# A change to a kernel

A Trainium2 kernel in raw Bass for eight cores. Each change is traced through the code before it is run; then its result is given, and at the end why.

## The inputs

From the reference program:

~~~python
kernel_name = 'mk_adj_preln_d2_adj_r2_4b2689'
~~~

The reference program's inputs, by name, type and shape, before any split over the cores:

~~~text
x: float32 [4096, 128]
adj: float32 [4096, 4096]
L0_gnn_kernel: float32 [128, 128]
L0_gnn_bias: float32 [128]
L0_gnn_beta: float32 [4096]
L1_gnn_W_msg: float32 [128, 128]
L1_gnn_b_msg: float32 [128]
L1_gnn_W_q: float32 [128, 128]
L1_gnn_W_k: float32 [128, 128]
L1_gnn_gate_bias: float32 []
L1_gnn_W_upd: float32 [256, 128]
L1_gnn_b_upd: float32 [128]
L1_gnn_ln_gamma: float32 [128]
L1_gnn_ln_beta: float32 [128]
~~~

## The kernel

This version passes the check below. Parts that the changes do not touch are left out, as marked.

~~~python
import concourse.bass as bass
from concourse import mybir
from contextlib import ExitStack
CORES = 8
P = 128
N = 4096
F = 128
W = N // CORES
BLOCKS = N // W
CHUNKS = N // P
QUAD = W // P
QUADS = CHUNKS // QUAD
PAIR = 2
UNITS = CHUNKS // PAIR
RING = 5
TILE_RING = 5
LN_EPS = 1e-5
NATIVE = {0: range(UNITS), 1: (0,)}
LO_ON_VECTOR_GATED = (0, 3, 7, 11)
LO_ON_VECTOR = (3, 7, 11)
GROUP_START = [0, 4, 8, 12, 16, 24]
GROUP_SIZE = [4, 4, 4, 4, 8, 8]
GROUPS = len(GROUP_SIZE)
GROUP_MAX = max(GROUP_SIZE)
X_AFTER_QUAD = {0: (1, 2), 1: (3,), 2: (4,), 3: (5,)}
ROWS_AFTER_QUAD = 1
WEIGHTS_AFTER_QUAD = 9
GATED_FROM = 2
IN_STREAM = 6
F32 = mybir.dt.float32
F32R = mybir.dt.float32r
ALU = mybir.AluOpType
ACT = mybir.ActivationFunctionType
X_STATS_AT = {1: 3, 3: 4, 5: 5}
X_SHIFT_AT = {1: 2, 2: 3, 4: 4, 6: 5}
PE_G, ACT_G_HI, DVE_G_LO = 3, 7, 11
WARM_UP = 16
(PE_PROJECT, PE_TURN, PE_MESSAGE, PE_MSG_TURN, PE_OWN, PE_QUERY) = 1, 9, 11, 13, 14, 17
(ACT_SUMS, ACT_DEG, ACT_RELU, ACT_TURNED, ACT_MSG, ACT_MSG_OUT, ACT_OWN, ACT_Q_HI) = 3, 1, 11, 14, 16, 18, 19, 21
(DVE_DEG, DVE_RESIDUAL, DVE_SHIFT, DVE_MSGT_LO, DVE_Q_LO) = 1, 5, 7, 17, 20
POOL_RSTD = 7
DVE_OWN = 15
ACT_LOAD = 3
ACT_SQUARE = 7
PE_LOGITS = (3, 9)
ACT_SIGMOID = (8, 14)
DVE_GATE = (9, 14)
AGGREGATE = (11, 14)
FIRST_LATER = 1
def native(b, k):
    return k in NATIVE.get(b, ())
def epilogues(b, k):
    return [(e, k + (b - 1 - e) * UNITS) for e in (b - 2, b - 1) if e >= 0]
def gated(b):
    return b - GATED_FROM if GATED_FROM <= b < GATED_FROM + IN_STREAM else None
def gate_stage(b, k, places):
    x = gated(b)
    return [(x, pr) for pr in range(2)
            if x is not None and k == min(places[pr] + (FIRST_LATER if x == 0 else 0), UNITS - 1)]
SPLIT = [(b, k) for b in range(BLOCKS) for k in range(UNITS) if not native(b, k)]
NATIVES = [(b, k) for b in range(BLOCKS) for k in range(UNITS) if native(b, k)]
LO_VECTOR = [(b, k) for b, k in SPLIT if k in (LO_ON_VECTOR if gated(b) is None else LO_ON_VECTOR_GATED)]
LO_POOL = [u for u in SPLIT if u not in LO_VECTOR]
DEG_OPS = UNITS - 1
def gnn_kernel(nc, x, adj_t, weights, rows, cols, out):
    ctx = ExitStack()
    with ctx:
        def sb(name, shape, dt=F32):
            return ctx.enter_context(nc.sbuf_tensor(name, shape, dt))
        def pb(name, shape):
            return ctx.enter_context(nc.psum_tensor(name, shape, F32))
        def sem(name):
            return ctx.enter_context(nc.semaphore(name))
        adj = sb("adj", [P, RING, QUAD, W])
# ... lines 75 to 80 left out
        msg = sb("msg", [P, CHUNKS, F])
        msgt_hi = sb("msgt_hi", [P, N], F32R)
        msgt_lo = sb("msgt_lo", [P, N], F32R)
        q_hi = sb("q_hi", [P, W], F32R)
# ... lines 85 to 87 left out
        agg_sb = sb("agg_sb", [P, W])
        node_a = sb("node_a", [P, QUAD, F])
        node_b = sb("node_b", [P, W])
        msgt_f = sb("msgt_f", [P, W])
        w_sb = sb("w_sb", [P, 6, F])
        W0, WMSG, WU_H, WU_A, WQ_T, WK_T = (w_sb[:, k, :] for k in range(6))
        rows_sb = sb("rows_sb", [P, 4 * F + 1])
        BIAS0, B_UPD, GAMMA, BETA_LN = (rows_sb[:, k * F:(k + 1) * F] for k in range(4))
        GATE_BIAS = rows_sb[:, 4 * F:4 * F + 1]
        cols_sb = sb("cols_sb", [P, CHUNKS + 1])
        B_MSG = cols_sb[:, CHUNKS:CHUNKS + 1]
        g_hi = sb("g_hi", [P, F], F32R)
        g_lo = sb("g_lo", [P, F], F32R)
        ident = sb("ident", [P, P])
        ones = sb("ones", [P, 1])
        minus_half = sb("minus_half", [P, GROUP_MAX])
        eps = sb("eps", [P, GROUP_MAX])
        stats_sb = sb("stats_sb", [P, QUAD, 6])
        mean_var_sb = sb("mean_var_sb", [P, QUAD, 2])
        ve_sb = sb("ve_sb", [P, 3, QUAD])
        inv_deg = sb("inv_deg", [P, QUAD])
        LN_BLOCK = (stats_sb[:, :, :], mean_var_sb[:, :, :], ve_sb[:, 0, :], ve_sb[:, 1, :], ve_sb[:, 2, :])
        def ln_group(g):
            n = GROUP_SIZE[g]
            room = agg_sb[:, 11 * GROUP_START[g]:11 * (GROUP_START[g] + n)]
            return (room[:, 0:6 * n].rearrange("p (k s) -> p k s", s=6),
                    room[:, 6 * n:8 * n].rearrange("p (k s) -> p k s", s=2),
                    room[:, 8 * n:9 * n], room[:, 9 * n:10 * n], room[:, 10 * n:11 * n])
        agg_ps = pb("agg_ps", [P, 2, W])
# ... lines 117 to 119 left out
        scr = pb("scr", [P, W])
# ... lines 121 to 123 left out
        cols_landed = sem("cols_landed")
        adj_landed = [sem(f"adj_landed{r}") for r in range(RING)]
        gate_adj_landed = sem("gate_adj_landed")
        consts_ready = sem("consts_ready")
        ident_zeroed = sem("ident_zeroed")
        ident_ready = sem("ident_ready")
        bn_done = sem("bn_done")
        stats_ready = sem("stats_ready")
        eps_added = sem("eps_added")
        rstd_ready = sem("rstd_ready")
        shift_ready = sem("shift_ready")
        h_ready = sem("h_ready")
        h_hi_ready = sem("h_hi_ready")
        h_lo_ready = sem("h_lo_ready")
        bias_added = sem("bias_added")
        g_ready = sem("g_ready")
        g_hi_ready = sem("g_hi_ready")
        g_lo_ready = sem("g_lo_ready")
        diagonal_set = sem("diagonal_set")
        deg_added = sem("deg_added")
        deg_copied = sem("deg_copied")
        deg_done = sem("deg_done")
        last_degrees_ready = sem("last_degrees_ready")
        native_used = sem("native_used")
# ... lines 148 to 154 left out
        inv_ready = sem("inv_ready")
# ... lines 156 to 159 left out
        msgt_ready = sem("msgt_ready")
        msgt_copied = sem("msgt_copied")
        msgt_split = sem("msgt_split")
        msg_turned = sem("msg_turned")
        msg_ready = sem("msg_ready")
        own_updated = sem("own_updated")
# ... lines 166 to 181 left out
        def sub(ap, e):
            return ap[:, e * P:(e + 1) * P]
        def nodes(ap, b):
            return ap[:, b * QUAD:(b + 1) * QUAD, :]
        def block_cols(ap, b):
            return ap[:, b * W:(b + 1) * W]
        def by_chunk(ap):
            return ap.rearrange("p (a f) -> p a f", a=QUAD)
        def adj_unit(b, k):
            return adj[:, (b * QUADS + k // 2) % RING, k % 2 * PAIR:(k % 2 + 1) * PAIR, :]
        def gate_tile(x):
            if x < IN_STREAM:
                return gate_adj[:, :, :]
            return adj[:, (BLOCKS * QUADS + x - IN_STREAM) % RING, :, :]
        def gate_pair(x, pr):
            return gate_tile(x)[:, pr * PAIR:(pr + 1) * PAIR, :]
        def logits_of(m):
            return deg_ps if m >= 2 * IN_STREAM and m % 2 else logit_ps
        def half_cols(ap, half):
            return ap[:, half * W // 2:(half + 1) * W // 2]
        def half_nodes(ap, b, half):
            return ap[:, b * QUAD + half * PAIR:b * QUAD + (half + 1) * PAIR, :]
        def last_projected_half(half):
            return scr[:, 0:W // 2] if half == 0 else agg_ps[:, 1, 0:W // 2]
        def last_half(half):
            return agg_ps[:, half, 0:W // 2]
        def ln_half(half):
            pair = slice(half * PAIR, (half + 1) * PAIR)
            return (stats_sb[:, pair, :], mean_var_sb[:, pair, :], ve_sb[:, 0, pair], ve_sb[:, 1, pair],
                    ve_sb[:, 2, pair])
        def landed(eng, d):
            eng.wait_ge(adj_landed[d % RING], 16 * (d // RING + 1))
        def gate_tile_landed(eng, x):
            if x < IN_STREAM:
                eng.wait_ge(gate_adj_landed, 16 * (x + 1))
            else:
                landed(eng, BLOCKS * QUADS + x - IN_STREAM)
        def adj_ready(eng, b, k):
            landed(eng, b * QUADS + k // 2)
            if k // 2 == b:
                eng.wait_ge(diagonal_set, b + 1)
        def wait_lo(eng, unit):
            if unit in LO_POOL:
                eng.wait_ge(lo_pool_ready, LO_POOL.index(unit) + 1)
            else:
                eng.wait_ge(lo_vector_ready, LO_VECTOR.index(unit) + 1)
        def tile_slot(unit):
            return SPLIT.index(unit) % TILE_RING
        def tile_free(eng, unit):
            before = SPLIT.index(unit) - TILE_RING
            if before >= 0:
                eng.wait_ge(split_used, before + 1)
        def group_of(c):
            return max(g for g in range(GROUPS) if GROUP_START[g] <= c)
        def group_cols(ap, g):
            return ap[:, GROUP_START[g]:GROUP_START[g] + GROUP_SIZE[g], :]
        LAST = BLOCKS - 1
        LN_FIRST = GROUPS
        LN_END = LN_FIRST + BLOCKS + 1
        block = ctx.enter_context(nc.Block())
        @block.sync
        def _(sp):
            def tile_done(d):
                b, q = d // QUADS, d % QUADS
                for k in (2 * q, 2 * q + 1):
                    if native(b, k):
                        sp.wait_ge(native_used, NATIVES.index((b, k)) + 1)
                    else:
                        wait_lo(sp, (b, k))
                sp.wait_ge(deg_added, b * DEG_OPS + 2 * q + 1)
            def load(d, b, q):
                if d >= RING:
                    tile_done(d - RING)
                sp.dma_start(adj[:, d % RING, :, :], adj_t[b, q]).then_inc(adj_landed[d % RING], 16)
            def load_x(g):
                sp.dma_start(group_cols(x1, g), group_cols(x, g)).then_inc(x_landed[g], 16)
            load_x(0)
            for d in range(BLOCKS * QUADS):
                load(d, d // QUADS, d % QUADS)
                for g in X_AFTER_QUAD.get(d, ()):
                    load_x(g)
                if d == ROWS_AFTER_QUAD:
                    sp.dma_start(rows_sb[:, :], rows.partition_broadcast(P)).then_inc(rows_landed, 16)
                if d == WEIGHTS_AFTER_QUAD:
                    sp.dma_start(w_sb[:, :, :], weights).then_inc(w_landed, 16)
            for x_tail in range(IN_STREAM, BLOCKS):
                load(BLOCKS * QUADS + x_tail - IN_STREAM, 0, x_tail)
            for half in range(2):
                sp.wait_ge(out_ready, half + 1)
                sp.dma_start(half_cols(out, half), half_nodes(node_a, 0, half).rearrange("p a f -> p (a f)")).then_inc(
                    out_stored, 16)
            sp.wait_ge(out_stored, 32)
        @block.tensor
        def _(pe):
            def split_products(dst, w_hi, w_lo, m_hi, m_lo, start, stop, before_lo=None):
                pe.matmul(dst, w_hi, m_hi, start=start, stop=False)
                pe.matmul(dst, w_lo, m_hi, start=False, stop=False)
                if before_lo is not None:
                    before_lo()
                return pe.matmul(dst, w_hi, m_lo, start=False, stop=stop)
            def neighbour_sums(b, k):
                dst = agg_ps[:, b % 2, :]
                if k == 0 and b >= 2:
                    pe.wait_ge(msg_ready, b - 1)
                unit = (b, k)
                for i in range(PAIR):
                    c = k * PAIR + i
                    start, stop = c == 0, c == CHUNKS - 1
                    if native(b, k):
                        if i == 0:
                            adj_ready(pe, b, k)
                            pe.wait_ge(h_ready, group_of(c) + 1)
                        mm = pe.matmul(dst, msg[:, c, :], adj_unit(b, k)[:, i, :], start=start, stop=stop)
                    else:
                        if i == 0:
                            if b == 1:
                                pe.wait_ge(h_lo_ready, group_of(c) + 1)
                            pe.wait_ge(hi_ready, SPLIT.index(unit) + 1)
                        s = tile_slot(unit)
                        mm = split_products(dst, h_hi[:, c, :], h_lo[:, c, :], tile_hi[:, s, i, :], tile_lo[:, s, i, :],
                                            start, stop, (lambda: wait_lo(pe, unit)) if i == 0 else None)
                mm.then_inc(native_used if native(b, k) else split_used, 1)
            def project(e):
                spare = agg_ps[:, e % 2, :]
                pe.wait_ge(sums_copied, e + 1)
                pe.wait_ge(deg_done, e + 1)
                if e == 0:
                    pe.wait_ge(w_landed, 16)
                else:
                    pe.wait_ge(msgt_copied, 2 * e)
                for a in range(QUAD):
                    pe.matmul(spare[:, a:a + 1], sub(deg_sb, a), ones[:, 0:1], start=True, stop=True)
                for a in range(QUAD):
                    mm = pe.matmul(sub(scr, a), sub(agg_sb, a), W0, start=True, stop=True)
                mm.then_inc(projected, 1)
            def turn(e):
                pe.wait_ge(h2_ready, e + 1)
                for a in range(QUAD):
                    mm = pe.transpose(sub(agg_ps[:, e % 2, :], a), node_a[:, a, :], ident[:, :])
                mm.then_inc(h2_turned, 1)
            def message(e):
                pe.wait_ge(h2t_ready, e + 1)
                pe.matmul(scr[:, :], WMSG, node_b[:, :], start=True, stop=True).then_inc(msgt_ready, 1)
# ... lines 325 to 329 left out
            def own_update():
                pe.wait_ge(h2t_ready, 1)
                for a in range(QUAD):
                    mm = pe.matmul(sub(logit_ps[:, 1, :], a), sub(node_b, a), WU_H, start=True, stop=True)
                mm.then_inc(own_updated, 1)
            def query():
                pe.wait_ge(g_lo_ready, 1)
                pe.wait_ge(msgt_split, 1)
                split_products(logit_ps[:, 0, :], g_hi[:, :], g_lo[:, :], block_cols(msgt_hi, 0),
                               block_cols(msgt_lo, 0), True, True).then_inc(q_ready, 1)
# ... lines 340 to 356 left out
            def aggregate(x, pr, parts=(0, 1)):
# ... lines 358 to 363 left out
                if parts[-1] == PAIR - 1:
                    mm.then_inc(pair_used, 1)
            def last_degrees():
                pe.wait_ge(deg_done, BLOCKS)
                pe.wait_ge(msg_ready, LAST)
                for a in range(QUAD):
                    mm = pe.matmul(agg_ps[:, 0, a:a + 1], sub(deg_sb, a), ones[:, 0:1], start=True, stop=True)
                mm.then_inc(last_degrees_ready, 1)
            def last_project(half):
                pe.wait_ge(sums_copied, BLOCKS + half)
                if half == 0:
                    pe.wait_ge(msgt_copied, 2 * LAST)
                else:
                    pe.wait_ge(sums_copied, BLOCKS + 1)
                for i in range(PAIR):
                    mm = pe.matmul(sub(last_projected_half(half), i), sub(agg_sb, half * PAIR + i), W0, start=True,
                                   stop=True)
                mm.then_inc(projected, 1)
            def last_turn(half):
                pe.wait_ge(h2_ready, BLOCKS + half)
                for i in range(PAIR):
                    mm = pe.transpose(sub(last_half(half), i), node_a[:, half * PAIR + i, :], ident[:, :])
                mm.then_inc(h2_turned, 1)
            def last_message(half):
                pe.wait_ge(h2t_ready, BLOCKS + half)
                pe.matmul(last_half(half), WMSG, half_cols(node_b, half), start=True,
                          stop=True).then_inc(msgt_ready, 1)
# ... lines 391 to 395 left out
            def epilogue(e, k):
                if k == PE_PROJECT:
                    project(e)
                if k == PE_TURN:
                    turn(e)
                if k == PE_MESSAGE:
                    message(e)
                if k == PE_MSG_TURN:
                    message_turn(e)
                if k == PE_OWN and e == 0:
                    own_update()
                if k == PE_QUERY and e == 0:
                    query()
            pe.wait_ge(consts_ready, 3)
            pe.wait_ge(ident_ready, 1)
            for _ in range(WARM_UP):
                pe.matmul(scr[:, 0:P], ident[:, :], ident[:, :], start=True, stop=True)
            for b in range(BLOCKS):
                for k in range(UNITS):
                    neighbour_sums(b, k)
                    if b == 1 and k == PE_G:
                        pe.matmul(logit_ps[:, 0, 0:F], WQ_T, WK_T, start=True, stop=True).then_inc(g_ready, 1)
                    for e, place in epilogues(b, k):
                        epilogue(e, place)
# ... lines 420 to 449 left out
        def _(act):
# ... lines 451 to 455 left out
            def h_group(g):
                _, _, _, rstd, shift = ln_group(g)
                act.wait_ge(shift_ready, g + 1)
                for n in range(GROUP_SIZE[g]):
                    c = GROUP_START[g] + n
                    i = act.activation(msg[:, c, :], x1[:, c, :], ACT.Relu, bias=shift[:, n:n + 1],
                                       scale=rstd[:, n:n + 1])
                i.then_inc(h_ready, 1)
            def h_part_hi(g):
                act.wait_ge(h_ready, g + 1)
                act.activation(group_cols(h_hi, g), group_cols(msg, g), ACT.Copy).then_inc(h_hi_ready, 1)
            def adj_hi(b, k):
                unit = (b, k)
                if native(b, k):
                    return
                adj_ready(act, b, k)
                tile_free(act, unit)
                act.activation(tile_hi[:, tile_slot(unit), :, :], adj_unit(b, k), ACT.Copy).then_inc(hi_ready, 1)
            def copy_degrees(e):
                act.wait_ge(deg_added, (e + 1) * DEG_OPS)
                if e:
                    act.wait_ge(projected, e)
                act.activation(deg_sb[:, :], deg_ps[:, 0, :], ACT.Copy).then_inc(deg_copied, 1)
            def copy_sums(e):
                last = (e, UNITS - 1)
                if native(*last):
                    act.wait_ge(native_used, NATIVES.index(last) + 1)
                else:
                    act.wait_ge(split_used, SPLIT.index(last) + 1)
                if e:
                    act.wait_ge(projected, e)
                act.activation(agg_sb[:, :], agg_ps[:, e % 2, :], ACT.Copy).then_inc(sums_copied, 1)
            def relu(e):
                act.wait_ge(shift_ready, LN_FIRST + e + 1)
                if e:
                    act.wait_ge(h2_turned, e)
# ... lines 492 to 495 left out
            def turned(e):
                act.wait_ge(h2_turned, e + 1)
                if e:
                    act.wait_ge(msgt_ready, e)
                if e == 1:
                    act.wait_ge(own_updated, 1)
                act.activation(node_b[:, :], agg_ps[:, e % 2, :], ACT.Copy).then_inc(h2t_ready, 1)
            def message_copy(e):
                act.wait_ge(msgt_ready, e + 1)
                if e:
                    act.wait_ge(msg_turned, e)
                    act.wait_ge(msgt_split, e)
                act.activation(msgt_f[:, :], scr[:, :], ACT.Identity, bias=B_MSG).then_inc(msgt_copied, 1)
                act.activation(block_cols(msgt_hi, e), scr[:, :], ACT.Identity, bias=B_MSG).then_inc(msgt_copied, 1)
            def message_out(e):
                act.wait_ge(msg_turned, e + 1)
                if e == 0:
                    act.wait_ge(h_lo_ready, GROUPS)
                    act.wait_ge(native_used, len(NATIVES))
                act.activation(nodes(msg, e), by_chunk(agg_ps[:, e % 2, :]), ACT.Copy).then_inc(msg_ready, 1)
            def own_copy():
                act.wait_ge(own_updated, 1)
                act.activation(u1[:, :, :], by_chunk(logit_ps[:, 1, :]), ACT.Copy).then_inc(own_copied, 1)
            def query_hi():
                act.wait_ge(q_ready, 1)
                act.activation(q_hi[:, :], logit_ps[:, 0, :], ACT.Copy).then_inc(q_hi_ready, 1)
            def square(x):
                gate_tile_landed(act, x)
                act.activation(gate_tile(x), gate_tile(x), ACT.Square).then_inc(squared, 1)
# ... lines 525 to 529 left out
            def epilogue(e, k):
                if k == ACT_DEG:
                    copy_degrees(e)
                if k == ACT_SUMS:
                    copy_sums(e)
                if k == ACT_RELU:
                    relu(e)
                if k == ACT_TURNED:
                    turned(e)
                if k == ACT_MSG:
                    message_copy(e)
                if k == ACT_MSG_OUT:
                    message_out(e)
                if k == ACT_OWN and e == 0:
                    own_copy()
                if k == ACT_Q_HI and e == 0:
                    query_hi()
            for g in range(GROUPS):
                h_group(g)
                if g:
                    h_part_hi(g - 1)
            h_part_hi(GROUPS - 1)
            act.wait_ge(rows_landed, 16)
            act.wait_ge(cols_landed, 16)
            for b in range(BLOCKS):
                for k in range(UNITS):
                    adj_hi(b, k)
                    for e, place in epilogues(b, k):
                        epilogue(e, place)
                    if k == ACT_LOAD and gated(b) is not None:
                        load_gate_adj(gated(b))
                    if b == 1 and k == ACT_G_HI:
                        act.wait_ge(g_ready, 1)
                        act.activation(g_hi[:, :], logit_ps[:, 0, 0:F], ACT.Copy).then_inc(g_hi_ready, 1)
                    if gated(b) is not None and k == ACT_SQUARE:
                        square(gated(b))
# ... lines 566 to 570 left out
            message_out(LAST - 1)
            square(LAST)
            act.wait_ge(split_used, len(SPLIT))
            act.wait_ge(projected, LAST)
            for half in range(2):
                act.activation(half_cols(agg_sb, half), half_cols(agg_ps[:, 1, :], half), ACT.Copy).then_inc(
                    sums_copied, 1)
            act.wait_ge(h2_turned, LAST)
            for half in range(2):
                if half == 0:
                    sigmoid(LAST - 1, 0)
                act.wait_ge(shift_ready, LN_FIRST + BLOCKS + half)
                for i in range(PAIR):
                    a = half * PAIR + i
# ... lines 585 to 611 left out
        def _(dve):
            dve.memset(ones[:, :], 1.0).then_inc(consts_ready, 1)
            dve.memset(minus_half[:, :], -0.5).then_inc(consts_ready, 1)
            dve.memset(eps[:, :], LN_EPS).then_inc(consts_ready, 1)
            def layer_stats(parts, n, ln):
                for k, part in enumerate(parts):
                    i = dve.bn_stats(ln[0][:, k, :], part)
                i.then_inc(bn_done, 1)
                dve.wait_ge(bn_done, n + 1)
                for k in range(len(parts)):
                    i = dve.bn_aggr(ln[1][:, k, :], ln[0][:, k, :])
                i.then_inc(stats_ready, 1)
            def layer_shift(n, ln):
                dve.wait_ge(rstd_ready, n + 1)
                dve.scalar_tensor_tensor(out=ln[4], in0=ln[1][:, :, 0], scalar=-1.0, in1=ln[3], op0=ALU.mult,
                                         op1=ALU.mult).then_inc(shift_ready, 1)
            def x_stats(g):
                dve.wait_ge(x_landed[g], 16)
                layer_stats([x1[:, GROUP_START[g] + n, :] for n in range(GROUP_SIZE[g])], g, ln_group(g))
            def set_diagonal(b):
                landed(dve, b * QUADS + b)
                for a in range(QUAD):
                    at = sub(adj[:, (b * QUADS + b) % RING, a, :], a)
                    c = b * QUAD + a
                    i = dve.scalar_tensor_tensor(out=at, in0=ident[:, :], scalar=cols_sb[:, c:c + 1], in1=at,
                                                 op0=ALU.mult, op1=ALU.add)
                i.then_inc(diagonal_set, 1)
            def add_degrees(b, k):
                if k == 0:
                    return
                if k == 1 or k % 2 == 0:
                    adj_ready(dve, b, k)
                here = adj_unit(b, k)
                if k == 1:
                    if b:
                        dve.wait_ge(deg_done, b)
                    dve.tensor_tensor(deg_ps[:, :, :], adj_unit(b, 0), here, ALU.add).then_inc(deg_added, 1)
                    return
                dve.wait_ge(deg_added, b * DEG_OPS + k - 1)
                dve.tensor_tensor(deg_ps[:, :, :], deg_ps[:, :, :], here, ALU.add).then_inc(deg_added, 1)
            def finish_degrees(b):
                dve.wait_ge(deg_copied, b + 1)
                dve.tensor_tensor(deg_sb[:, :], deg_ps[:, 1, :], deg_sb[:, :], ALU.add).then_inc(deg_done, 1)
            def part_lo(b, k):
                unit = (b, k)
                dve.wait_ge(hi_ready, SPLIT.index(unit) + 1)
                s = tile_slot(unit)
                dve.tensor_tensor(tile_lo[:, s, :, :], adj_unit(b, k), tile_hi[:, s, :, :].bitcast(F32),
                                  ALU.subtract).then_inc(lo_vector_ready, 1)
            def residual(e):
                dve.wait_ge(projected, e + 1)
                dve.reciprocal(inv_deg[:, :], agg_ps[:, e % 2, 0:QUAD]).then_inc(inv_ready, 1)
                dve.wait_ge(inv_ready, e + 1)
                dve.wait_ge(bias_added, group_of(e * QUAD) + 1)
                for a in range(QUAD):
                    c = e * QUAD + a
                    i = dve.scalar_tensor_tensor(out=x1[:, c, :], in0=sub(scr, a), scalar=inv_deg[:, a:a + 1],
                                                 in1=x1[:, c, :], op0=ALU.mult, op1=ALU.add)
                i.then_inc(x1_ready, 1)
                dve.wait_ge(x1_ready, e + 1)
                if e:
                    dve.wait_ge(h2_ready, e)
                layer_stats([x1[:, e * QUAD + a, :] for a in range(QUAD)], LN_FIRST + e, LN_BLOCK)
            def message_t_lo(e):
                dve.wait_ge(msgt_copied, 2 * (e + 1))
                dve.tensor_tensor(block_cols(msgt_lo, e), msgt_f[:, :], block_cols(msgt_hi, e).bitcast(F32),
                                  ALU.subtract).then_inc(msgt_split, 1)
            def own_terms():
                dve.wait_ge(own_copied, 1)
                dve.tensor_tensor(u1[:, :, :], u1[:, :, :], B_UPD.unsqueeze(1).broadcast_to([P, QUAD, F]),
                                  ALU.add).then_inc(u1_ready, 1)
                dve.wait_ge(h2_ready, 1)
                dve.tensor_tensor(nodes(x1, 0), nodes(x1, 0), BETA_LN.unsqueeze(1).broadcast_to([P, QUAD, F]),
                                  ALU.add).then_inc(beta_added, 1)
            def query_lo():
                dve.wait_ge(q_hi_ready, 1)
                dve.tensor_tensor(q_lo[:, :], logit_ps[:, 0, :], q_hi[:, :].bitcast(F32),
                                  ALU.subtract).then_inc(q_lo_ready, 1)
            def gates(x, pr):
                m = 2 * x + pr
                dve.wait_ge(squared, x + 1)
                dve.wait_ge(sig_ready, m + 1)
                dve.tensor_tensor(gate_pair(x, pr), gate_pair(x, pr), logits_of(m)[:, :, :],
                                  ALU.mult).then_inc(gate_ready, 1)
            def epilogue(e, k):
                if k == DVE_RESIDUAL:
                    residual(e)
                if k == DVE_SHIFT:
                    layer_shift(LN_FIRST + e, LN_BLOCK)
                if k == DVE_MSGT_LO:
                    message_t_lo(e)
                if k == DVE_Q_LO and e == 0:
                    query_lo()
            x_stats(0)
            layer_shift(0, ln_group(0))
            dve.wait_ge(cols_landed, 16)
            dve.wait_ge(ident_ready, 1)
            set_diagonal(0)
            x_stats(1)
            x_stats(2)
            layer_shift(1, ln_group(1))
            for b in range(BLOCKS):
                for k in range(UNITS):
                    if (b, k) in LO_VECTOR:
                        part_lo(b, k)
                    if b and k == max(2 * b - 2, 1):
                        set_diagonal(b)
                    if b and k == DVE_DEG:
                        finish_degrees(b - 1)
                    add_degrees(b, k)
                    if b == 0 and k in X_STATS_AT:
                        x_stats(X_STATS_AT[k])
                    if b == 0 and k in X_SHIFT_AT:
                        layer_shift(X_SHIFT_AT[k], ln_group(X_SHIFT_AT[k]))
                    if b == 1 and k == DVE_G_LO:
                        dve.wait_ge(g_hi_ready, 1)
                        dve.tensor_tensor(g_lo[:, :], logit_ps[:, 0, 0:F], g_hi[:, :].bitcast(F32),
                                          ALU.subtract).then_inc(g_lo_ready, 1)
                        dve.wait_ge(rows_landed, 16)
                    for e, place in epilogues(b, k):
# ... lines 732 to 736 left out
            message_t_lo(LAST - 1)
            finish_degrees(LAST)
            dve.wait_ge(last_degrees_ready, 1)
            dve.reciprocal(inv_deg[:, :], agg_ps[:, 0, 0:QUAD]).then_inc(inv_ready, 1)
            dve.wait_ge(inv_ready, BLOCKS)
            dve.wait_ge(bias_added, GROUPS)
            dve.wait_ge(h2_ready, LAST)
            for half in range(2):
# ... lines 745 to 754 left out
            def last_turned(half):
                dve.wait_ge(h2_turned, BLOCKS + half)
                dve.tensor_copy(half_cols(node_b, half), last_half(half)).then_inc(h2t_ready, 1)
            layer_shift(LN_FIRST + LAST, ln_half(0))
            gates(LAST - 1, 0)
            layer_shift(LN_FIRST + LAST + 1, ln_half(1))
            dve.wait_ge(msgt_ready, LAST)
            last_turned(0)
            gates(LAST - 1, 1)
            last_turned(1)
            for half in range(2):
                dve.wait_ge(msgt_copied, 2 * (BLOCKS + half))
                dve.tensor_tensor(half_cols(block_cols(msgt_lo, LAST), half), half_cols(msgt_f, half),
                                  half_cols(block_cols(msgt_hi, LAST), half).bitcast(F32),
                                  ALU.subtract).then_inc(msgt_split, 1)
            for half in range(2):
                gates(LAST, half)
# ... lines 772 to 791 left out
        def _(pool):
            pool.memset(ident[:, :], 0.0).then_inc(ident_zeroed, 1)
            pool.wait_ge(ident_zeroed, 1)
            pool.affine_select(out=ident[:, :], in_=ident[:, :], compare_op=ALU.not_equal, fill=1.0, base=0,
                               pattern=[[-1, P]], channel_multiplier=1).then_inc(ident_ready, 1)
            pool.wait_ge(consts_ready, 3)
            def inv_std(n, ln):
                rows_n = ln[2].shape[1]
                pool.wait_ge(stats_ready, n + 1)
                pool.tensor_tensor(ln[2], ln[1][:, :, 1], eps[:, 0:rows_n], ALU.add).then_inc(eps_added, 1)
                pool.wait_ge(eps_added, n + 1)
                pool.tensor_tensor(ln[3], ln[2], minus_half[:, 0:rows_n], ALU.pow).then_inc(rstd_ready, 1)
            def h_part_lo(g):
                pool.wait_ge(h_hi_ready, g + 1)
                pool.tensor_tensor(group_cols(h_lo, g), group_cols(msg, g), group_cols(h_hi, g).bitcast(F32),
                                   ALU.subtract).then_inc(h_lo_ready, 1)
            def add_bias(g):
                pool.wait_ge(h_ready, g + 1)
                here = group_cols(x1, g)
                pool.tensor_tensor(here, here, BIAS0.unsqueeze(1).broadcast_to([P, GROUP_SIZE[g], F]),
                                   ALU.add).then_inc(bias_added, 1)
            def adj_lo(b, k):
                unit = (b, k)
                pool.wait_ge(hi_ready, SPLIT.index(unit) + 1)
                s = tile_slot(unit)
                pool.tensor_tensor(tile_lo[:, s, :, :], adj_unit(b, k), tile_hi[:, s, :, :].bitcast(F32),
                                   ALU.subtract).then_inc(lo_pool_ready, 1)
            inv_std(0, ln_group(0))
            inv_std(1, ln_group(1))
            inv_std(2, ln_group(2))
            pool.wait_ge(rows_landed, 16)
            add_bias(0)
            inv_std(3, ln_group(3))
            add_bias(1)
            h_part_lo(0)
            h_part_lo(1)
            inv_std(4, ln_group(4))
            add_bias(2)
            h_part_lo(2)
            inv_std(5, ln_group(5))
            add_bias(3)
            h_part_lo(3)
            add_bias(4)
            h_part_lo(4)
            h_part_lo(5)
            add_bias(5)
            for b in range(BLOCKS):
                for k in range(UNITS):
                    if (b, k) in LO_POOL:
                        adj_lo(b, k)
                    if b > 0 and k == POOL_RSTD:
                        inv_std(LN_FIRST + b - 1, LN_BLOCK)
            for first in (LN_FIRST + LAST, LN_END):
                for half in range(2):
                    inv_std(first + half, ln_half(half))
def kernel(x, adj, L0_gnn_kernel, L0_gnn_bias, L0_gnn_beta, L1_gnn_W_msg, L1_gnn_b_msg, L1_gnn_W_q, L1_gnn_W_k,
           L1_gnn_gate_bias, L1_gnn_W_upd, L1_gnn_b_upd, L1_gnn_ln_gamma, L1_gnn_ln_beta):
    import numpy as _np
# ... lines 850 to 874 left out
    args = [nc.dram_tensor(k, v.shape, _mybir.dt.from_np(v.dtype), kind="ExternalInput").ap()
            for k, v in in_maps[0].items()]
    out = nc.dram_tensor("out_0", (P, W), _mybir.dt.float32, kind="ExternalOutput").ap()
# ... lines 878 to 882 left out
~~~

## The check

Each version is built for the chip and then run in the instruction-level simulator with its race detector on. The run must end, and the outputs must be finite and agree with the reference within bounds. A version can fail by a data race, a semaphore race, a deadlock, NaN or inf, wrong values, a read of memory that it has not written, or a refusal by the build. The simulator fills memory that was never written with NaN and refuses most reads of bytes that still belong to an earlier tile.

## Change 1, to the kernel above

~~~diff
--- before.py
+++ after.py
@@ -15,13 +15,12 @@
 RING = 5
 TILE_RING = 5
 LN_EPS = 1e-5
-NATIVE = {0: range(UNITS), 1: (0,)}
-LO_ON_VECTOR_GATED = (0, 3, 7, 11)
+NATIVE = {b: range(UNITS) if b == 0 else (14, 15) for b in range(BLOCKS)}
+LO_ON_VECTOR_GATED = (3, 7, 11)
 LO_ON_VECTOR = (3, 7, 11)
 GROUP_START = [0, 4, 8, 12, 16, 24]
 GROUP_SIZE = [4, 4, 4, 4, 8, 8]
 GROUPS = len(GROUP_SIZE)
-GROUP_MAX = max(GROUP_SIZE)
 X_AFTER_QUAD = {0: (1, 2), 1: (3,), 2: (4,), 3: (5,)}
 ROWS_AFTER_QUAD = 1
 WEIGHTS_AFTER_QUAD = 9
@@ -32,14 +31,14 @@
 ALU = mybir.AluOpType
 ACT = mybir.ActivationFunctionType
 X_STATS_AT = {1: 3, 3: 4, 5: 5}
-X_SHIFT_AT = {1: 2, 2: 3, 4: 4, 6: 5}
 PE_G, ACT_G_HI, DVE_G_LO = 3, 7, 11
 WARM_UP = 16
-(PE_PROJECT, PE_TURN, PE_MESSAGE, PE_MSG_TURN, PE_OWN, PE_QUERY) = 1, 9, 11, 13, 14, 17
+(PE_PROJECT, PE_TURN, PE_MESSAGE, PE_MSG_TURN, PE_OWN, PE_QUERY) = 1, 9, 11, 13, 12, 17
 (ACT_SUMS, ACT_DEG, ACT_RELU, ACT_TURNED, ACT_MSG, ACT_MSG_OUT, ACT_OWN, ACT_Q_HI) = 3, 1, 11, 14, 16, 18, 19, 21
-(DVE_DEG, DVE_RESIDUAL, DVE_SHIFT, DVE_MSGT_LO, DVE_Q_LO) = 1, 5, 7, 17, 20
+(DVE_DEG, DVE_RESIDUAL, DVE_MSGT_LO, DVE_Q_LO) = 1, 5, 17, 20
 POOL_RSTD = 7
 DVE_OWN = 15
+ACT_DIAGONAL = 8
 ACT_LOAD = 3
 ACT_SQUARE = 7
 PE_LOGITS = (3, 9)
@@ -88,7 +87,7 @@
         agg_sb = sb("agg_sb", [P, W])
         node_a = sb("node_a", [P, QUAD, F])
         node_b = sb("node_b", [P, W])
-        msgt_f = sb("msgt_f", [P, W])
+        msgt_f = node_b
         w_sb = sb("w_sb", [P, 6, F])
         W0, WMSG, WU_H, WU_A, WQ_T, WK_T = (w_sb[:, k, :] for k in range(6))
         rows_sb = sb("rows_sb", [P, 4 * F + 1])
@@ -96,12 +95,12 @@
         GATE_BIAS = rows_sb[:, 4 * F:4 * F + 1]
         cols_sb = sb("cols_sb", [P, CHUNKS + 1])
         B_MSG = cols_sb[:, CHUNKS:CHUNKS + 1]
-        g_hi = sb("g_hi", [P, F], F32R)
-        g_lo = sb("g_lo", [P, F], F32R)
+        g_hi = q_hi[:, 0:F]
+        g_lo = q_hi[:, F:2 * F]
         ident = sb("ident", [P, P])
+        diagonal = sb("diagonal", [P, QUAD, P])
         ones = sb("ones", [P, 1])
-        minus_half = sb("minus_half", [P, GROUP_MAX])
-        eps = sb("eps", [P, GROUP_MAX])
+        minus_half = sb("minus_half", [P, max(GROUP_SIZE)])
         stats_sb = sb("stats_sb", [P, QUAD, 6])
         mean_var_sb = sb("mean_var_sb", [P, QUAD, 2])
         ve_sb = sb("ve_sb", [P, 3, QUAD])
@@ -130,6 +129,7 @@
         bn_done = sem("bn_done")
         stats_ready = sem("stats_ready")
         eps_added = sem("eps_added")
+        mean_negated = sem("mean_negated")
         rstd_ready = sem("rstd_ready")
         shift_ready = sem("shift_ready")
         h_ready = sem("h_ready")
@@ -139,7 +139,9 @@
         g_ready = sem("g_ready")
         g_hi_ready = sem("g_hi_ready")
         g_lo_ready = sem("g_lo_ready")
-        diagonal_set = sem("diagonal_set")
+        diagonal_ready = sem("diagonal_ready")
+        diagonal_used = sem("diagonal_used")
+        degrees_summed = sem("degrees_summed")
         deg_added = sem("deg_added")
         deg_copied = sem("deg_copied")
         deg_done = sem("deg_done")
@@ -218,8 +220,6 @@
                 landed(eng, BLOCKS * QUADS + x - IN_STREAM)
         def adj_ready(eng, b, k):
             landed(eng, b * QUADS + k // 2)
-            if k // 2 == b:
-                eng.wait_ge(diagonal_set, b + 1)
         def wait_lo(eng, unit):
             if unit in LO_POOL:
                 eng.wait_ge(lo_pool_ready, LO_POOL.index(unit) + 1)
@@ -281,12 +281,10 @@
                 return pe.matmul(dst, w_hi, m_lo, start=False, stop=stop)
             def neighbour_sums(b, k):
                 dst = agg_ps[:, b % 2, :]
-                if k == 0 and b >= 2:
-                    pe.wait_ge(msg_ready, b - 1)
                 unit = (b, k)
                 for i in range(PAIR):
                     c = k * PAIR + i
-                    start, stop = c == 0, c == CHUNKS - 1
+                    start, stop = False, c == CHUNKS - 1
                     if native(b, k):
                         if i == 0:
                             adj_ready(pe, b, k)
@@ -301,6 +299,15 @@
                         mm = split_products(dst, h_hi[:, c, :], h_lo[:, c, :], tile_hi[:, s, i, :], tile_lo[:, s, i, :],
                                             start, stop, (lambda: wait_lo(pe, unit)) if i == 0 else None)
                 mm.then_inc(native_used if native(b, k) else split_used, 1)
+            def add_diagonal(b):
+                if b >= 2:
+                    pe.wait_ge(msg_ready, b - 1)
+                pe.wait_ge(diagonal_ready, b + 1)
+                pe.wait_ge(h_ready, group_of(b * QUAD) + 1)
+                for a in range(QUAD):
+                    mm = pe.matmul(sub(agg_ps[:, b % 2, :], a), msg[:, b * QUAD + a, :], diagonal[:, a, :], start=a == 0,
+                                   stop=False)
+                mm.then_inc(diagonal_used, 1)
             def project(e):
                 spare = agg_ps[:, e % 2, :]
                 pe.wait_ge(sums_copied, e + 1)
@@ -308,7 +315,7 @@
                 if e == 0:
                     pe.wait_ge(w_landed, 16)
                 else:
-                    pe.wait_ge(msgt_copied, 2 * e)
+                    pe.wait_ge(msgt_split, e)
                 for a in range(QUAD):
                     pe.matmul(spare[:, a:a + 1], sub(deg_sb, a), ones[:, 0:1], start=True, stop=True)
                 for a in range(QUAD):
@@ -372,7 +379,7 @@
             def last_project(half):
                 pe.wait_ge(sums_copied, BLOCKS + half)
                 if half == 0:
-                    pe.wait_ge(msgt_copied, 2 * LAST)
+                    pe.wait_ge(msgt_split, LAST)
                 else:
                     pe.wait_ge(sums_copied, BLOCKS + 1)
                 for i in range(PAIR):
@@ -406,12 +413,14 @@
                     own_update()
                 if k == PE_QUERY and e == 0:
                     query()
-            pe.wait_ge(consts_ready, 3)
+            pe.wait_ge(consts_ready, 2)
             pe.wait_ge(ident_ready, 1)
             for _ in range(WARM_UP):
                 pe.matmul(scr[:, 0:P], ident[:, :], ident[:, :], start=True, stop=True)
             for b in range(BLOCKS):
                 for k in range(UNITS):
+                    if k == 0:
+                        add_diagonal(b)
                     neighbour_sums(b, k)
                     if b == 1 and k == PE_G:
                         pe.matmul(logit_ps[:, 0, 0:F], WQ_T, WK_T, start=True, stop=True).then_inc(g_ready, 1)
@@ -471,6 +480,13 @@
                 adj_ready(act, b, k)
                 tile_free(act, unit)
                 act.activation(tile_hi[:, tile_slot(unit), :, :], adj_unit(b, k), ACT.Copy).then_inc(hi_ready, 1)
+            def set_diagonal(b):
+                if b:
+                    act.wait_ge(diagonal_used, b)
+                for a in range(QUAD):
+                    c = b * QUAD + a
+                    scale_op = act.activation(diagonal[:, a, :], ident[:, :], ACT.Identity, scale=cols_sb[:, c:c + 1])
+                scale_op.then_inc(diagonal_ready, 1)
             def copy_degrees(e):
                 act.wait_ge(deg_added, (e + 1) * DEG_OPS)
                 if e:
@@ -496,14 +512,13 @@
             def turned(e):
                 act.wait_ge(h2_turned, e + 1)
                 if e:
-                    act.wait_ge(msgt_ready, e)
-                if e == 1:
-                    act.wait_ge(own_updated, 1)
+                    act.wait_ge(msg_turned, e)
                 act.activation(node_b[:, :], agg_ps[:, e % 2, :], ACT.Copy).then_inc(h2t_ready, 1)
             def message_copy(e):
                 act.wait_ge(msgt_ready, e + 1)
-                if e:
-                    act.wait_ge(msg_turned, e)
+                if e == 0:
+                    act.wait_ge(own_updated, 1)
+                else:
                     act.wait_ge(msgt_split, e)
                 act.activation(msgt_f[:, :], scr[:, :], ACT.Identity, bias=B_MSG).then_inc(msgt_copied, 1)
                 act.activation(block_cols(msgt_hi, e), scr[:, :], ACT.Identity, bias=B_MSG).then_inc(msgt_copied, 1)
@@ -511,7 +526,7 @@
                 act.wait_ge(msg_turned, e + 1)
                 if e == 0:
                     act.wait_ge(h_lo_ready, GROUPS)
-                    act.wait_ge(native_used, len(NATIVES))
+                act.wait_ge(native_used, max(n for n, (b, k) in enumerate(NATIVES) if k // 2 == e) + 1)
                 act.activation(nodes(msg, e), by_chunk(agg_ps[:, e % 2, :]), ACT.Copy).then_inc(msg_ready, 1)
             def own_copy():
                 act.wait_ge(own_updated, 1)
@@ -544,16 +559,20 @@
                     own_copy()
                 if k == ACT_Q_HI and e == 0:
                     query_hi()
+            act.wait_ge(cols_landed, 16)
+            act.wait_ge(ident_ready, 1)
+            set_diagonal(0)
             for g in range(GROUPS):
                 h_group(g)
                 if g:
                     h_part_hi(g - 1)
             h_part_hi(GROUPS - 1)
             act.wait_ge(rows_landed, 16)
-            act.wait_ge(cols_landed, 16)
             for b in range(BLOCKS):
                 for k in range(UNITS):
                     adj_hi(b, k)
+                    if k == ACT_DIAGONAL and b < LAST:
+                        set_diagonal(b + 1)
                     for e, place in epilogues(b, k):
                         epilogue(e, place)
                     if k == ACT_LOAD and gated(b) is not None:
@@ -571,6 +590,7 @@
             message_out(LAST - 1)
             square(LAST)
             act.wait_ge(split_used, len(SPLIT))
+            act.wait_ge(native_used, len(NATIVES))
             act.wait_ge(projected, LAST)
             for half in range(2):
                 act.activation(half_cols(agg_sb, half), half_cols(agg_ps[:, 1, :], half), ACT.Copy).then_inc(
@@ -612,7 +632,6 @@
         def _(dve):
             dve.memset(ones[:, :], 1.0).then_inc(consts_ready, 1)
             dve.memset(minus_half[:, :], -0.5).then_inc(consts_ready, 1)
-            dve.memset(eps[:, :], LN_EPS).then_inc(consts_ready, 1)
             def layer_stats(parts, n, ln):
                 for k, part in enumerate(parts):
                     i = dve.bn_stats(ln[0][:, k, :], part)
@@ -621,21 +640,9 @@
                 for k in range(len(parts)):
                     i = dve.bn_aggr(ln[1][:, k, :], ln[0][:, k, :])
                 i.then_inc(stats_ready, 1)
-            def layer_shift(n, ln):
-                dve.wait_ge(rstd_ready, n + 1)
-                dve.scalar_tensor_tensor(out=ln[4], in0=ln[1][:, :, 0], scalar=-1.0, in1=ln[3], op0=ALU.mult,
-                                         op1=ALU.mult).then_inc(shift_ready, 1)
             def x_stats(g):
                 dve.wait_ge(x_landed[g], 16)
                 layer_stats([x1[:, GROUP_START[g] + n, :] for n in range(GROUP_SIZE[g])], g, ln_group(g))
-            def set_diagonal(b):
-                landed(dve, b * QUADS + b)
-                for a in range(QUAD):
-                    at = sub(adj[:, (b * QUADS + b) % RING, a, :], a)
-                    c = b * QUAD + a
-                    i = dve.scalar_tensor_tensor(out=at, in0=ident[:, :], scalar=cols_sb[:, c:c + 1], in1=at,
-                                                 op0=ALU.mult, op1=ALU.add)
-                i.then_inc(diagonal_set, 1)
             def add_degrees(b, k):
                 if k == 0:
                     return
@@ -658,10 +665,15 @@
                 s = tile_slot(unit)
                 dve.tensor_tensor(tile_lo[:, s, :, :], adj_unit(b, k), tile_hi[:, s, :, :].bitcast(F32),
                                   ALU.subtract).then_inc(lo_vector_ready, 1)
+            def inverse_degrees(e, sums):
+                dve.tensor_tensor(inv_deg[:, :], sums, cols_sb[:, e * QUAD:(e + 1) * QUAD],
+                                  ALU.add).then_inc(degrees_summed, 1)
+                dve.wait_ge(degrees_summed, e + 1)
+                dve.reciprocal(inv_deg[:, :], inv_deg[:, :]).then_inc(inv_ready, 1)
+                dve.wait_ge(inv_ready, e + 1)
             def residual(e):
                 dve.wait_ge(projected, e + 1)
-                dve.reciprocal(inv_deg[:, :], agg_ps[:, e % 2, 0:QUAD]).then_inc(inv_ready, 1)
-                dve.wait_ge(inv_ready, e + 1)
+                inverse_degrees(e, agg_ps[:, e % 2, 0:QUAD])
                 dve.wait_ge(bias_added, group_of(e * QUAD) + 1)
                 for a in range(QUAD):
                     c = e * QUAD + a
@@ -674,8 +686,9 @@
                 layer_stats([x1[:, e * QUAD + a, :] for a in range(QUAD)], LN_FIRST + e, LN_BLOCK)
             def message_t_lo(e):
                 dve.wait_ge(msgt_copied, 2 * (e + 1))
-                dve.tensor_tensor(block_cols(msgt_lo, e), msgt_f[:, :], block_cols(msgt_hi, e).bitcast(F32),
-                                  ALU.subtract).then_inc(msgt_split, 1)
+                dve.scalar_tensor_tensor(out=block_cols(msgt_lo, e), in0=scr[:, :], scalar=B_MSG,
+                                         in1=block_cols(msgt_hi, e).bitcast(F32), op0=ALU.add,
+                                         op1=ALU.subtract).then_inc(msgt_split, 1)
             def own_terms():
                 dve.wait_ge(own_copied, 1)
                 dve.tensor_tensor(u1[:, :, :], u1[:, :, :], B_UPD.unsqueeze(1).broadcast_to([P, QUAD, F]),
@@ -696,33 +709,23 @@
             def epilogue(e, k):
                 if k == DVE_RESIDUAL:
                     residual(e)
-                if k == DVE_SHIFT:
-                    layer_shift(LN_FIRST + e, LN_BLOCK)
                 if k == DVE_MSGT_LO:
                     message_t_lo(e)
                 if k == DVE_Q_LO and e == 0:
                     query_lo()
             x_stats(0)
-            layer_shift(0, ln_group(0))
-            dve.wait_ge(cols_landed, 16)
-            dve.wait_ge(ident_ready, 1)
-            set_diagonal(0)
             x_stats(1)
             x_stats(2)
-            layer_shift(1, ln_group(1))
+            dve.wait_ge(cols_landed, 16)
             for b in range(BLOCKS):
                 for k in range(UNITS):
                     if (b, k) in LO_VECTOR:
                         part_lo(b, k)
-                    if b and k == max(2 * b - 2, 1):
-                        set_diagonal(b)
                     if b and k == DVE_DEG:
                         finish_degrees(b - 1)
                     add_degrees(b, k)
                     if b == 0 and k in X_STATS_AT:
                         x_stats(X_STATS_AT[k])
-                    if b == 0 and k in X_SHIFT_AT:
-                        layer_shift(X_SHIFT_AT[k], ln_group(X_SHIFT_AT[k]))
                     if b == 1 and k == DVE_G_LO:
                         dve.wait_ge(g_hi_ready, 1)
                         dve.tensor_tensor(g_lo[:, :], logit_ps[:, 0, 0:F], g_hi[:, :].bitcast(F32),
@@ -737,8 +740,7 @@
             message_t_lo(LAST - 1)
             finish_degrees(LAST)
             dve.wait_ge(last_degrees_ready, 1)
-            dve.reciprocal(inv_deg[:, :], agg_ps[:, 0, 0:QUAD]).then_inc(inv_ready, 1)
-            dve.wait_ge(inv_ready, BLOCKS)
+            inverse_degrees(LAST, agg_ps[:, 0, 0:QUAD])
             dve.wait_ge(bias_added, GROUPS)
             dve.wait_ge(h2_ready, LAST)
             for half in range(2):
@@ -755,9 +757,7 @@
             def last_turned(half):
                 dve.wait_ge(h2_turned, BLOCKS + half)
                 dve.tensor_copy(half_cols(node_b, half), last_half(half)).then_inc(h2t_ready, 1)
-            layer_shift(LN_FIRST + LAST, ln_half(0))
             gates(LAST - 1, 0)
-            layer_shift(LN_FIRST + LAST + 1, ln_half(1))
             dve.wait_ge(msgt_ready, LAST)
             last_turned(0)
             gates(LAST - 1, 1)
@@ -794,13 +794,20 @@
             pool.wait_ge(ident_zeroed, 1)
             pool.affine_select(out=ident[:, :], in_=ident[:, :], compare_op=ALU.not_equal, fill=1.0, base=0,
                                pattern=[[-1, P]], channel_multiplier=1).then_inc(ident_ready, 1)
-            pool.wait_ge(consts_ready, 3)
-            def inv_std(n, ln):
+            pool.wait_ge(consts_ready, 2)
+            def inv_std(n, ln, shifted):
                 rows_n = ln[2].shape[1]
                 pool.wait_ge(stats_ready, n + 1)
-                pool.tensor_tensor(ln[2], ln[1][:, :, 1], eps[:, 0:rows_n], ALU.add).then_inc(eps_added, 1)
+                pool.tensor_scalar(ln[2], ln[1][:, :, 1], LN_EPS, None, ALU.add).then_inc(eps_added, 1)
+                if shifted:
+                    pool.tensor_scalar(ln[4], ln[1][:, :, 0], -1.0, None, ALU.mult).then_inc(mean_negated, 1)
                 pool.wait_ge(eps_added, n + 1)
                 pool.tensor_tensor(ln[3], ln[2], minus_half[:, 0:rows_n], ALU.pow).then_inc(rstd_ready, 1)
+            def normaliser(n, ln):
+                inv_std(n, ln, True)
+                pool.wait_ge(rstd_ready, n + 1)
+                pool.wait_ge(mean_negated, n + 1)
+                pool.tensor_tensor(ln[4], ln[4], ln[3], ALU.mult).then_inc(shift_ready, 1)
             def h_part_lo(g):
                 pool.wait_ge(h_hi_ready, g + 1)
                 pool.tensor_tensor(group_cols(h_lo, g), group_cols(msg, g), group_cols(h_hi, g).bitcast(F32),
@@ -816,19 +823,19 @@
                 s = tile_slot(unit)
                 pool.tensor_tensor(tile_lo[:, s, :, :], adj_unit(b, k), tile_hi[:, s, :, :].bitcast(F32),
                                    ALU.subtract).then_inc(lo_pool_ready, 1)
-            inv_std(0, ln_group(0))
-            inv_std(1, ln_group(1))
-            inv_std(2, ln_group(2))
+            normaliser(0, ln_group(0))
+            normaliser(1, ln_group(1))
+            normaliser(2, ln_group(2))
             pool.wait_ge(rows_landed, 16)
             add_bias(0)
-            inv_std(3, ln_group(3))
+            normaliser(3, ln_group(3))
             add_bias(1)
             h_part_lo(0)
             h_part_lo(1)
-            inv_std(4, ln_group(4))
+            normaliser(4, ln_group(4))
             add_bias(2)
             h_part_lo(2)
-            inv_std(5, ln_group(5))
+            normaliser(5, ln_group(5))
             add_bias(3)
             h_part_lo(3)
             add_bias(4)
@@ -840,10 +847,11 @@
                     if (b, k) in LO_POOL:
                         adj_lo(b, k)
                     if b > 0 and k == POOL_RSTD:
-                        inv_std(LN_FIRST + b - 1, LN_BLOCK)
-            for first in (LN_FIRST + LAST, LN_END):
-                for half in range(2):
-                    inv_std(first + half, ln_half(half))
+                        normaliser(LN_FIRST + b - 1, LN_BLOCK)
+            for half in range(2):
+                normaliser(LN_FIRST + LAST + half, ln_half(half))
+            for half in range(2):
+                inv_std(LN_END + half, ln_half(half), False)
 def kernel(x, adj, L0_gnn_kernel, L0_gnn_bias, L0_gnn_beta, L1_gnn_W_msg, L1_gnn_b_msg, L1_gnn_W_q, L1_gnn_W_k,
            L1_gnn_gate_bias, L1_gnn_W_upd, L1_gnn_b_upd, L1_gnn_ln_gamma, L1_gnn_ln_beta):
     import numpy as _np
~~~

### Trace

1. Hunks in order.
 - Constants: NATIVE becomes all units of block 0 and (14, 15) of every later block; the gated vector list loses 0; PE_OWN goes from 14 to 12; ACT_DIAGONAL = 8.
 - Buffers: `msgt_f = node_b`; g_hi and g_lo become q_hi columns 0:128 and 128:256; `diagonal` is added; `eps` goes.
 - Semaphores: mean_negated, diagonal_ready, diagonal_used and degrees_summed are new; diagonal_set goes.
 - PE: `add_diagonal(b)` opens the bank of agg_ps and all neighbour sums use start=False; project and last_project wait msgt_split.
 - ACT: set_diagonal, and new waits in turned, message_copy, message_out and the tail.
 - DVE: set_diagonal and layer_shift go; inverse_degrees is added; message_t_lo reads scr.
 - Pool: normaliser makes the shift.

2. Is the accumulation sound with no start in neighbour_sums? `start=a==0` on the first diagonal matmul clears the whole 2 KiB bank over four quadrants (M=128). The Trainium skill's PSUM page says a matmul without the first flag overwrites where the bit is clear. So a=1, 2, 3 overwrite columns 128..511, and every column is written before `neighbour_sums(b, 0)` adds to it. No other start falls in that bank during the block: project(b-1) writes the other bank.

3. Is the bank free when add_diagonal starts? For b>=2, `pe.wait_ge(msg_ready, b - 1)` moved with it and stands before the first matmul. message_out(b-2) runs on ACT at (b,2). Before that ACT does adj_hi(b,0..2). With 14 split units per block, unit (b,2) needs the slot of (b-1,11), already used. DVE reaches the end of b-1 without PE block b. No cycle.

4. Is the diagonal mathematically the same? The old code added ident*cols[c] to quad b, chunk a, columns a. The new one multiplies msg chunk b*4+a by that diagonal into columns a. Degrees lose that term; inverse_degrees adds `cols_sb[:, e * QUAD:(e + 1) * QUAD]`, the same column per node. Both match. DVE still has `dve.wait_ge(cols_landed, 16)` before its loop.

5. Does the diagonal buffer have a race? Its writer set_diagonal(b+1), at ACT (b,8), waits `diagonal_used, b+1`, which add_diagonal(b) gives; PE waits `diagonal_ready, b + 1`. First trip: ACT waits cols_landed and ident_ready, then writes. The issuer of cols is not in printed code; no printed block of SP, DVE or Pool issues it, so it lies in left-out lines, and the wait is only moved earlier on ACT past printed h_group work. Last: `b < LAST` makes 8 diagonals in all.

6. Do the natives of blocks 1..7 read clean h? They use msg chunks 28..31, block 7 of msg. message_out(e) for e<=6 writes blocks 0..6 only. Its wait is the largest n with k//2 == e: for e=0, unit (0,1), index 1, value 2; for e=3, unit (0,7), value 8; for e=6, unit (0,13), value 14. add_diagonal(e) reads block e earlier in PE order than message_turn(e), whose msg_turned is waited for. The h_lo_ready wait for GROUPS covers Pool's reads at e=0, and later ones follow.

7. Is the end of each block known? copy_sums(e) takes `NATIVES.index((e,15)) + 1`: 16, 18, ..., and matmuls complete in program order, so the split units are finished too. The tail waits both split_used 98 and native_used 30. SP's tile_done handles both kinds per unit.

8. Can msgt_f over node_b be overwritten too early? message_copy(e) writes it after msgt_ready e+1, so message(e) has read it. own_update, the other reader, is covered by `own_updated, 1` at e=0; PE place 12 precedes message_turn at 13, so no cycle. turned(e) waits msg_turned e, covering message_turn(e-1). DVE no longer reads it in the stream.

9. And in the tail? last_turned(0) on DVE writes node_b columns 0:256 after h2_turned 8, from last_turn(0), which lies after message_turn(6) in PE order; that one is the final reader. ACT's last msgt_f halves are in left-out lines; the DVE reads wait `msgt_copied, 2 * (BLOCKS + half)`, and halves are disjoint. The bodies of message_turn and last_message_turn are not shown either.

10. scr now has a late DVE reader at place 17. ACT's two copies finish first (`msgt_copied, 2*(e+1)`), so no ACT/DVE bank clash. The next writer, project(e+1), waits msgt_split e+1; last_project(0) waits 7, given by message_t_lo(6). Cycle? PE project(e) at (e+1,1) needs DVE message_t_lo(e-1) at (e+1,1), which needs finish_degrees(e), hence ACT copy_degrees at (e+1,1) and message_copy(e-1) at (e+1,0). None needs project(e). The operands are legal: one PSUM tensor, one SBUF tensor, one SBUF scalar.

11. q_hi aliasing: ACT writes g_hi, DVE g_lo, PE query reads both, then query_hi waits q_ready before writing q_hi. Ordered.

12. Pool shift: mean_negated counts n = 0..14 with no gaps, and inv_std(15), inv_std(16) skip it without needing it. The product waits rstd_ready and mean_negated. Overwriting ve_sb[:,2] while relu(e-1) reads it? stats_ready for e follows `dve.wait_ge(h2_ready, e)`, so that relu is finished; the same wait keeps the mean intact for Pool. Group scratch in agg_sb ends at column 352; copy_sums(0) comes after ACT's six shift_ready waits. The tensor_scalar operands are SBUF only.

13. consts_ready: two memsets remain, and both PE and Pool wait for 2. Startup: stats 0..2 run before adj; stats 3 needs quad 0 only; all x loads are issued by quad 3, before SP first waits at d=5. PE's add_diagonal(0) needs h_ready 1, from shift 0. No loop.

14. inv_deg in place: degrees_summed e+1 separates add from reciprocal, inv_ready separates that from use, and x1_ready separates earlier uses from the next write. The count reaches 8 at LAST.

15. Space: 2048 B for diagonal against 2048 B for msgt_f and 1024 B for g freed; it shrinks.

16. No fault is found. The riskiest new access is the shared node_b/msgt_f, closed by `act.wait_ge(msg_turned, e)`, with a remainder in unseen tail lines. The forecast is that the version should pass.

Verdict before the run: it passes the check (chance of passing: 85 in 100).

### Result

The version passed the check. It also gave the right result on a Trainium2 chip.

## Why change 1 passed

A near version deadlocked:

~~~text
DeadlockException: Deadlock detected!
simulate(): machine quiescent with 14 timeline(s) still parked — deadlock:
  Core 0: PE waits for ACT, ACT waits for PE.
  Core 0: PE is stuck at I-578 (EventSemaphore, just before kernel.py:277): msg_ready (Sem155) is 0 and must be >= 1. ACT I-1865 (Activation, kernel.py:532) would add 1, but ACT is stuck at it; 8 more instructions would add to it.
  Core 0: ACT is stuck at I-1865 (Activation, kernel.py:532): native_used (Sem138) is 18 and must be >= 30. PE I-750 (Matmult, kernel.py:294) would add 1, but comes 132 i
~~~

From that version to this one (the hunks that bear on the fault; 8 others are left out):

~~~diff
--- before.py
+++ after.py
@@ -282,10 +282,8 @@
             def neighbour_sums(b, k):
                 dst = agg_ps[:, b % 2, :]
-                if k == 0 and b >= 2:
-                    pe.wait_ge(msg_ready, b - 1)
                 unit = (b, k)
                 for i in range(PAIR):
                     c = k * PAIR + i
-                    start, stop = c == 0, c == CHUNKS - 1
+                    start, stop = False, c == CHUNKS - 1
                     if native(b, k):
                         if i == 0:
@@ -302,10 +300,11 @@
                                             start, stop, (lambda: wait_lo(pe, unit)) if i == 0 else None)
                 mm.then_inc(native_used if native(b, k) else split_used, 1)
-            def add_diagonal(b, half):
-                pe.wait_ge(diagonal_ready, 2 * b + half + 1)
+            def add_diagonal(b):
+                if b >= 2:
+                    pe.wait_ge(msg_ready, b - 1)
+                pe.wait_ge(diagonal_ready, b + 1)
                 pe.wait_ge(h_ready, group_of(b * QUAD) + 1)
-                for i in range(PAIR):
-                    a = half * PAIR + i
-                    mm = pe.matmul(sub(agg_ps[:, b % 2, :], a), msg[:, b * QUAD + a, :], diagonal[:, i, :], start=False,
+                for a in range(QUAD):
+                    mm = pe.matmul(sub(agg_ps[:, b % 2, :], a), msg[:, b * QUAD + a, :], diagonal[:, a, :], start=a == 0,
                                    stop=False)
                 mm.then_inc(diagonal_used, 1)
@@ -529,5 +527,5 @@
                 if e == 0:
                     act.wait_ge(h_lo_ready, GROUPS)
-                    act.wait_ge(native_used, len(NATIVES))
+                act.wait_ge(native_used, max(n for n, (b, k) in enumerate(NATIVES) if k // 2 == e) + 1)
                 act.activation(nodes(msg, e), by_chunk(agg_ps[:, e % 2, :]), ACT.Copy).then_inc(msg_ready, 1)
             def own_copy():
@@ -592,4 +591,5 @@
             square(LAST)
             act.wait_ge(split_used, len(SPLIT))
+            act.wait_ge(native_used, len(NATIVES))
             act.wait_ge(projected, LAST)
             for half in range(2):
~~~

The easiest place to break is `message_out(e)`, which overwrites block e of `msg`, a block that native matmuls read. In this version NATIVE holds 16 units of block 0 and units 14, 15 of blocks 1 to 7, 30 in all. The near version kept `act.wait_ge(native_used, len(NATIVES))` at e == 0. Its ACT stopped there with native_used at 18, which is 16 + 2: blocks 0 and 1 finished. The other 12 increments lie in blocks 2 to 7, and PE stood before block 2 with msg_ready 0, needing 1. That increment comes from the blocked `message_out(0)`, so the cycle is closed by program order in the code.

In place of the near version's full count this version has `act.wait_ge(native_used, max(n for n, (b, k) in enumerate(NATIVES) if k // 2 == e) + 1)`. It gives 2, 4, ..., 14 for e = 0 to 6, all from block 0. It is also enough: later natives read chunks 28 to 31, block 7, which `message_out` never writes in the loop. `add_diagonal(e)` reads block e before `message_turn(e)` on PE, and ACT waits `msg_turned, e + 1`. The full count moves to the tail, after all PE blocks can run. The original kernel's 17 natives ended at (1, 0), so its full wait was reachable.

The trace in hindsight. The forecast was right. Step 6 decided it, with the values 2, 8 and 14 recounted from NATIVES; step 3 added that `message_out(b-2)` is reachable at (b,2) because (b,2) reuses the slot of (b-1,11). Step 6 gave the values as overwrite protection and did not name the cycle that a count of 30 would make. Steps 5, 8 and 9 rested partly on left-out lines, among them the cols load, `message_turn`, `last_message_turn` and ACT's last `msgt_f` halves. The pass settles those doubts for the simulator, and the chip run gave the right result.

To carry over. When a change adds members to a list whose full length is a wait's threshold, recount where the last increments are issued. If they come after a point that the waiting engine must itself release, wait only for the readers of the bytes being overwritten.
